# A change to a kernel

A Trainium2 kernel in Tile for eight cores. Each change is traced through the code before it is run; then its result is given, and at the end why.

## The inputs

From the reference program:

~~~python
kernel_name = 'mk_seq_postln_d1_jaxref_r8_814f01'
~~~

The reference program's inputs, by name, type and shape, before any split over the cores:

~~~text
L0_attn_x: bfloat16 [16, 512, 128]
L0_attn_Wq: bfloat16 [128, 1024]
L0_attn_Wk: bfloat16 [128, 1024]
L0_attn_Wv: bfloat16 [128, 1024]
L0_attn_Wg: bfloat16 [128, 1024]
L0_attn_Wo: bfloat16 [1024, 128]
L0_ffn_lin0_w: bfloat16 [128, 128]
L0_ffn_lin0_b: bfloat16 [128]
L0_ffn_swi1_w1: bfloat16 [128, 128]
L0_ffn_swi1_b1: bfloat16 [128]
L0_ffn_swi1_w2: bfloat16 [128, 128]
L0_ffn_swi1_b2: bfloat16 [128]
L0_ffn_gate_w: bfloat16 [8, 128]
L0_ffn_exp_w1: bfloat16 [8, 128, 128]
L0_ffn_exp_w3: bfloat16 [8, 128, 128]
L0_ffn_exp_w2: bfloat16 [8, 128, 128]
L0_ffn_sh_w1: bfloat16 [128, 256]
L0_ffn_sh_w3: bfloat16 [128, 256]
L0_ffn_sh_w2: bfloat16 [256, 128]
L0_ffn_lin1_w: bfloat16 [128, 128]
L0_ffn_lin1_b: bfloat16 [128]
L0_ffn_swi2_w1: bfloat16 [128, 128]
L0_ffn_swi2_b1: bfloat16 [128]
L0_ffn_swi2_w2: bfloat16 [128, 128]
L0_ffn_swi2_b2: bfloat16 [128]
~~~

## The kernel

This version passes the check below.

~~~python
import numpy as np
import ml_dtypes
import concourse.bass as bass
from concourse import mybir
BF = mybir.dt.bfloat16
FH = mybir.dt.float16
F32 = mybir.dt.float32
U16 = mybir.dt.uint16
ALU = mybir.AluOpType
AF = mybir.ActivationFunctionType
T = 512
D = 128
H = 8
G = 4
NC = 4
NE = 8
CORES = ("core_a", "core_b", "hbm")
LOW = (1, 2, 4, 8, 16)
def input_shard_spec():
    return {"L0_attn_x": (CORES, None, None)}
def _tables():
    p = np.arange(128)
    ident = np.eye(128, dtype=np.float32)
    place = np.zeros((128, 4, 128), np.float32)
    for j in range(4):
        place[32 * j:32 * j + 32, j, 32 * j:32 * j + 32] = np.eye(32)
    diag = np.tile(np.eye(32, dtype=np.float32), (4, 1))
    bf = np.concatenate([ident, place.reshape(128, 512), diag], axis=1).astype(ml_dtypes.bfloat16)
    masks = np.zeros((128, len(LOW), 16), np.uint16)
    s = p % 32
    for li, h in enumerate(LOW):
        for j in range(16):
            blk = j // h
            masks[:, li, j] = (s // (2 * h) == blk) & (s % (2 * h) < h)
    return bf, masks.reshape(128, -1)
def kernel(tc, ins, outs):
    nc = tc.nc
    out = outs[0]
    V, S, P, Y = nc.vector, nc.scalar, nc.gpsimd, nc.sync
    MM = nc.tensor.matmul
    tab_bf, tab_m = _tables()
    d_bf = nc.inline_tensor(tab_bf, name="tab_bf")
    d_m = nc.inline_tensor(tab_m, name="tab_m")
    from contextlib import ExitStack
    with ExitStack() as es:
        cp = es.enter_context(tc.sbuf_pool(name="const", bufs=1))
        wp = es.enter_context(tc.sbuf_pool(name="work", bufs=2))
        pp = es.enter_context(tc.psum_pool(name="ps", bufs=2))
        xt = cp.tile([128, 2, NC, D], BF, name="xt")
        xin = ins["L0_attn_x"]
        def load_x(s):
            Y.dma_start(out=xt[:, s], in_=xin[s].rearrange("(c p) d -> p c d", p=128))
        load_x(0)
        tb = cp.tile([128, 128 + 512 + 32], BF, name="tb")
        S.dma_start(out=tb[:], in_=d_bf[:, :])
        mk = cp.tile([128, len(LOW), 16], U16, name="mk")
        ident = tb[:, 0:128]
        place = tb[:, 128:640].rearrange("p (j m) -> p j m", j=4)
        dmask = tb[:, 640:672]
        def load(name, eng, shape=None, pat=None, **kw):
            ap = ins[name]
            if pat:
                src = ap.rearrange(pat, **kw)
            else:
                src = ap[tuple(slice(None) for _ in ap.shape)]
            t = cp.tile(list(src.shape), BF, name="w_" + name)
            eng.dma_start(out=t[:], in_=src)
            return t
        wk = load("L0_attn_Wk", Y)
        wq = load("L0_attn_Wq", S)
        wg = load("L0_attn_Wg", Y)
        S.dma_start(out=mk[:].rearrange("p l j -> p (l j)"), in_=d_m[:, :])
        load_x(1)
        wv = load("L0_attn_Wv", Y)
        wo = load("L0_attn_Wo", S, pat="(h v) d -> v h d", v=128)
        lin0 = load("L0_ffn_lin0_w", Y)
        s1w1 = load("L0_ffn_swi1_w1", Y)
        s1w2 = load("L0_ffn_swi1_w2", Y)
        gw = load("L0_ffn_gate_w", Y)
        ew1 = load("L0_ffn_exp_w1", Y, pat="e d h -> d e h")
        ew3 = load("L0_ffn_exp_w3", Y, pat="e d h -> d e h")
        ew2 = load("L0_ffn_exp_w2", Y, pat="e h d -> h e d")
        shw1 = load("L0_ffn_sh_w1", Y)
        shw3 = load("L0_ffn_sh_w3", Y)
        shw2 = load("L0_ffn_sh_w2", Y, pat="(a h) d -> h a d", h=128)
        lin1 = load("L0_ffn_lin1_w", Y)
        s2w1 = load("L0_ffn_swi2_w1", Y)
        s2w2 = load("L0_ffn_swi2_w2", Y)
        bcol = cp.tile([128, 4], BF, name="bcol")
        for i, n in enumerate(("lin0_b", "swi1_b1", "swi1_b2", "lin1_b")):
            Y.dma_start(out=bcol[:, i:i + 1], in_=ins["L0_ffn_" + n].rearrange("(p o) -> p o", o=1))
        brow = cp.tile([1, 2, D], BF, name="brow")
        for i, n in enumerate(("swi2_b1", "swi2_b2")):
            Y.dma_start(out=brow[:, i, :], in_=ins["L0_ffn_" + n].rearrange("(o d) -> o d", o=1))
        ones = cp.tile([128, 128], BF, name="ones")
        V.memset(ones[:], 1.0)
        mhalf = cp.tile([128, 32], F32, name="mhalf")
        V.memset(mhalf[:], -0.5)
        bcf = cp.tile([128, 4], F32, name="bcf")
        S.activation(bcf[:, 0:1], mhalf[:, 0:1], AF.Sigmoid)
        xT = cp.tile([128, 2, T], BF, name="xT")
        def transpose_x(s):
            tp = pp.tile([128, T], BF, name="tp", tag="low", bufs=2)
            for c in range(NC):
                nc.tensor.transpose(tp[:, c * 128:(c + 1) * 128], xt[:, s, c, :], ident)
            V.tensor_copy(xT[:, s, :], tp[:])
        transpose_x(0)
        wvo = cp.tile([128, H, D], BF, name="wvo")
        def make_wvo():
            wvT = cp.tile([128, H, D], BF, name="wvT")
            for hh in range(2):
                tp = pp.tile([128, T], BF, name="tp", tag="low", bufs=2)
                for j in range(4):
                    h = hh * 4 + j
                    nc.tensor.transpose(tp[:, j * 128:(j + 1) * 128], wv[:, h * 128:(h + 1) * 128], ident)
                V.tensor_copy(wvT[:, hh * 4:hh * 4 + 4, :].rearrange("p h d -> p (h d)"), tp[:])
            for hh in range(2):
                ps = pp.tile([128, 4, D], F32, name="wvops", tag="A", bufs=2)
                for j in range(4):
                    MM(ps[:, j, :], wvT[:, hh * 4 + j, :], wo[:, hh * 4 + j, :], start=True, stop=True)
                V.tensor_copy(wvo[:, hh * 4:hh * 4 + 4, :], ps[:])
        def project(s, gr, st, first):
            q = wp.tile([128, T, G], BF, name="q", bufs=4)
            k = wp.tile([128, T, G], BF, name="k", bufs=4)
            al = wp.tile([128, T, G], FH, name="al", bufs=4)
            sqk = wp.tile([128, T, G], BF, name="sqk", bufs=3)
            sqq = wp.tile([128, T, G], BF, name="sqq", bufs=3)
            st.update(q=q, k=k, al=al, sqk=sqk, sqq=sqq)
            n = 0
            todo = [(k, wk, AF.Copy), (q, wq, AF.Copy), (al, wg, AF.Sigmoid)]
            if not first:
                todo = todo[2:] + todo[:2]
            for dst, w, f in todo:
                for j in range(G):
                    tag = "A" if first and n % 2 else "proj"
                    n += 1
                    ps = pp.tile([128, T], F32, name="proj", tag=tag, bufs=2)
                    h = gr * G + j
                    MM(ps[:], w[:, h * 128:(h + 1) * 128], xT[:, s, :], start=True, stop=True)
                    if first and dst is k:
                        V.tensor_copy(dst[:, :, j], ps[:])
                    else:
                        S.activation(dst[:, :, j], ps[:], f)
                        if not first and dst is not al:
                            S.activation((sqk if dst is k else sqq)[:, :, j], ps[:], AF.Square)
                    if j % 2:
                        yield
        def norms(st, x):
            sq = st["sq" + x]
            ps = pp.tile([128, NC, G], F32, name="ssps", tag="low", bufs=2)
            for c in range(NC):
                for g in range(G):
                    MM(ps[:, c, g:g + 1], sq[:, c * 128:(c + 1) * 128, g], ones[:, 0:1], start=True, stop=True)
            ss = wp.tile([128, NC, G], F32, name="ss" + x)
            V.tensor_scalar(ss[:], ps[:], 1e-24, None, ALU.max)
            r = wp.tile([128, NC, G], F32, name="r" + x)
            P.tensor_tensor(r[:].rearrange("p c g -> p (c g)"), ss[:].rearrange("p c g -> p (c g)"), mhalf[:, 0:NC * G], ALU.pow)
            st["r" + x] = r
        def obank(name, c, tags=("o", "proj")):
            tag = tags[c % 2]
            return pp.tile([128, G, D], F32, name=name, tag=tag, bufs=1 if tag == "o" else 2)
        def values(s, gr, st):
            v = wp.tile([128, NC, G, D], BF, name="v")
            st["v"] = v
            r = st["rk"]
            for c in range(NC):
                ps = obank("vps", c, ("o", "proj") if st["first"] else ("A", "A"))
                MM(ps[:], xT[:, s, c * 128:(c + 1) * 128], wvo[:, gr * G:(gr + 1) * G, :], start=True, stop=True)
                V.tensor_tensor(v[:, c], ps[:], r[:, c, :].unsqueeze(2).to_broadcast([128, G, D]), ALU.mult)
                yield
        def attend(st):
            q, k, al = st["q"], st["k"], st["al"]
            Q = wp.tile([128, T, G], BF, name="Q")
            pw = {1: al}
            for h in (2, 4, 8, 16, 32, 64, 128):
                pw[h] = wp.tile([128, T // h, G], FH, name="P%d" % h)
            ad = wp.tile([128, G, NC, 32], BF, name="ad")
            A = wp.tile([128, G, NC, 128], BF, name="A")
            off = wp.tile([128, G, 6, 128], BF, name="off")
            st.update(A=A, off=off)
            V.tensor_tensor(Q[:], q[:], al[:], ALU.mult)
            for h in (1, 2, 4, 8, 16, 32, 64):
                Pe = pw[h][:].rearrange("p (n two) g -> p n two g", two=2)
                P.tensor_tensor(pw[2 * h][:], Pe[:, :, 0, :], Pe[:, :, 1, :], ALU.mult)
            ps = pp.tile([128, G, NC, 32], F32, name="low0", tag="low", bufs=2)
            for g in range(G):
                for c in range(NC):
                    for j in range(4):
                        t0 = c * 128 + 32 * j
                        MM(ps[32 * j:32 * j + 32, g, c, :], k[:, t0:t0 + 32, g], q[:, t0:t0 + 32, g], start=True, stop=True,
                           tile_position=(0, 32 * j))
            V.tensor_tensor(ad[:].rearrange("p g c j -> p (g c) j"), ps[:].rearrange("p g c j -> p (g c) j"),
                            dmask.unsqueeze(1).to_broadcast([128, G * NC, 32]), ALU.mult)
            yield
            def up(h):
                Pe = pw[h][:].rearrange("p (n two) g -> p n two g", two=2)
                n = T // (2 * h)
                Qv = Q[:].rearrange("p (n two h) g -> p n two h g", two=2, h=h)
                Kv = k[:].rearrange("p (n two h) g -> p n two h g", two=2, h=h)
                q0 = {64: 1, 128: 1}.get(h, 0)
                k1 = {64: 3, 128: 1}.get(h, n)
                if h == 1:
                    V.tensor_tensor(Qv[:, :, 1, 0, :], Qv[:, :, 1, 0, :], Pe[:, :, 0, :], ALU.mult)
                    V.tensor_tensor(Kv[:, :, 0, 0, :], Kv[:, :, 0, 0, :], Pe[:, :, 1, :], ALU.mult)
                else:
                    V.tensor_tensor(Qv[:, q0:, 1, :, :], Qv[:, q0:, 1, :, :],
                                    Pe[:, q0:, 0, :].unsqueeze(2).to_broadcast([128, n - q0, h, G]), ALU.mult)
                    V.tensor_tensor(Kv[:, :k1, 0, :, :], Kv[:, :k1, 0, :, :],
                                    Pe[:, :k1, 1, :].unsqueeze(2).to_broadcast([128, k1, h, G]), ALU.mult)
            if st["first"]:
                P.tensor_tensor(st["sqq"][:], q[:], q[:], ALU.mult)
            for li, h in enumerate(LOW):
                ps = pp.tile([128, G, NC, 16], F32, name="low", tag="low", bufs=2)
                for g in range(G):
                    for c in range(NC):
                        for j in range(4):
                            t0 = c * 128 + 32 * j
                            rhs = Q[:, t0:t0 + 32, g].rearrange("p (n two h) -> p n two h", two=2, h=h)[:, :, 1, :]
                            MM(ps[32 * j:32 * j + 32, g, c, :], k[:, t0:t0 + 32, g], rhs, start=True, stop=True,
                               tile_position=(0, 32 * j))
                n = 16 // h
                adv = ad[:].rearrange("p g c (n two h) -> p (g c) n two h", two=2, h=h)[:, :, :, 1, :]
                V.copy_predicated(
                    adv,
                    mk[:, li, :].rearrange("p (n h) -> p n h", h=h).unsqueeze(1).to_broadcast([128, G * NC, n, h]),
                    ps[:].rearrange("p g c (n h) -> p (g c) n h", h=h))
                up(h)
                if h == 2:
                    norms(st, "k")
                if h == 8:
                    norms(st, "q")
                yield
            dg = []
            for g in range(G):
                ps = pp.tile([128, NC, 128], F32, name="Aps", tag="A", bufs=2)
                for j in range(4):
                    MM(ps[:, :, 32 * j:32 * j + 32], place[:, j, :], ad[:, g], start=(j == 0), stop=True, skip_group_check=True)
                dg.append(ps)
                for c in range(NC):
                    for b in (0, 64):
                        t0 = c * 128 + b
                        MM(ps[b:b + 32, c, b + 32:b + 64], k[:, t0:t0 + 32, g], Q[:, t0 + 32:t0 + 64, g], start=False, stop=True,
                           tile_position=(0, b), skip_group_check=True)
                S.activation(A[:, g], ps[:], AF.Copy)
            up(32)
            yield
            for g2 in range(2):
                ps = pp.tile([128, 2, NC, 64], F32, name="A64", tag="A", bufs=2)
                for gg in range(2):
                    g = g2 * 2 + gg
                    for c in range(NC):
                        t0 = c * 128
                        MM(ps[0:64, gg, c, :], k[:, t0:t0 + 64, g], Q[:, t0 + 64:t0 + 128, g], start=True, stop=True)
                S.activation(A[0:64, 2 * g2:2 * g2 + 2, :, 64:128], ps[0:64], AF.Copy)
            up(64)
            yield
            for g2 in range(2):
                ps = pp.tile([128, 2, 2, 128], F32, name="o128", tag="A", bufs=2)
                for gg in range(2):
                    g = g2 * 2 + gg
                    for b in range(2):
                        t0 = b * 256
                        MM(ps[:, gg, b, :], k[:, t0:t0 + 128, g], Q[:, t0 + 128:t0 + 256, g], start=True, stop=True)
                S.activation(off[:, 2 * g2:2 * g2 + 2, 0:2, :], ps[:], AF.Copy)
            up(128)
            yield
            for g in range(G):
                ps = pp.tile([128, 2, 256], F32, name="o256", tag="A", bufs=2)
                for b in range(2):
                    MM(ps[:, b, :], k[:, b * 128:(b + 1) * 128, g], Q[:, 256:512, g], start=True, stop=True)
                S.activation(off[:, g, 2:6, :].rearrange("p b t -> p (b t)"), ps[:].rearrange("p b t -> p (b t)"), AF.Copy)
            yield
        OFF = {(0, 1): 0, (2, 3): 1, (0, 2): 2, (0, 3): 3, (1, 2): 4, (1, 3): 5}
        def outputs(st, res, c0, c1, tags):
            A, off, v, r = st["A"], st["off"], st["v"], st["rq"]
            for c in range(c0, c1):
                ps = obank("ops", c, tags)
                for g in range(G):
                    for i in range(c + 1):
                        lhsT = A[:, g, c, :] if i == c else off[:, g, OFF[(i, c)], :]
                        MM(ps[:, g, :], lhsT, v[:, i, g, :], start=(i == 0), stop=(i == c))
                ob = wp.tile([128, G, D], BF, name="ob", bufs=5)
                V.tensor_tensor(ob[:], ps[:], r[:, c, :].unsqueeze(2).to_broadcast([128, G, D]), ALU.mult)
                for g in range(G):
                    MM(res[:, c, :], ident, ob[:, g, :], start=False, stop=True, skip_group_check=True)
                yield
        def layernorm(src, dst, n, on_act):
            st = wp.tile([128, NC, 6], F32, name="st", bufs=3)
            mv = wp.tile([128, NC, 2], F32, name="mv", bufs=3)
            for c in range(n):
                V.bn_stats(st[:, c, :], src[:, c, :])
            for c in range(n):
                V.bn_aggr(mv[:, c, :], st[:, c, :])
            ve = wp.tile([128, NC], F32, name="ve", bufs=3)
            V.tensor_scalar(ve[:, 0:n], mv[:, 0:n, 1], 1e-5, None, ALU.add)
            rs = wp.tile([128, NC], F32, name="rs", bufs=3)
            P.tensor_tensor(rs[:, 0:n], ve[:, 0:n], mhalf[:, 0:n], ALU.pow)
            if on_act:
                nm = wp.tile([128, NC], F32, name="nm", bufs=3)
                V.scalar_tensor_tensor(nm[:, 0:n], mv[:, 0:n, 0], -1.0, rs[:, 0:n], ALU.mult, ALU.mult)
            for c in range(n):
                if on_act:
                    S.activation(dst[:, c, :], src[:, c, :], AF.Identity, bias=nm[:, c:c + 1], scale=rs[:, c:c + 1])
                else:
                    V.tensor_scalar(dst[:, c, :], src[:, c, :], mv[:, c, 0:1], rs[:, c:c + 1], ALU.subtract, ALU.mult)
        gwT = cp.tile([128, NE], BF, name="gwT")
        def ffn(x1, n, tags, pool_sc, key):
            N = n * 128
            tb2, tb1, tby = tags
            nb = dict(proj=2, low=2, A=2, o=1, res=1)
            def p2():
                if n <= 2:
                    t = pp.tile([128, 2, N], F32, name="fp2", tag=tb2, bufs=nb[tb2])
                    return t[:, 0, :], t[:, 1, :]
                return [pp.tile([128, N], F32, name="fps%d" % i, tag=tb2, bufs=nb[tb2])[:] for i in range(2)]
            def p1(dt=F32):
                return pp.tile([128, N], dt, name="fp1", tag=tb1, bufs=nb[tb1])
            def wt(name, bufs=2, dt=BF):
                return wp.tile([128, T], dt, name=name, bufs=bufs)[:, 0:N]
            tp = p1(BF)
            for c in range(n):
                nc.tensor.transpose(tp[:, c * 128:(c + 1) * 128], x1[:, c, :], ident)
            x1T = wt("x1T")
            V.tensor_copy(x1T, tp[:])
            a = p1()
            MM(a[:], lin0[:], x1T, start=True, stop=True)
            h0 = wt("h0")
            S.activation(h0, a[:], AF.Identity, bias=bcf[:, 0:1])
            a = p2()
            MM(a[0], s1w1[:], h0, start=True, stop=True)
            MM(a[1], s1w2[:], h0, start=True, stop=True)
            sl = wt("sl", 5)
            S.activation(sl, a[0], AF.Silu, bias=bcf[:, 1:2])
            h1 = wt("h1")
            V.scalar_tensor_tensor(h1, a[1], bcf[:, 2:3], sl, ALU.add, ALU.mult)
            yield
            lg = pp.tile([128, n, NE], F32, name="lg", tag=tb1, bufs=nb[tb1])
            for c in range(n):
                MM(lg[:, c, :], h1[:, c * 128:(c + 1) * 128], gwT[:], start=True, stop=True)
            rt = lambda name, w=NE, dt=F32: wp.tile([128, NC, w], dt, name=name)[:, 0:n, :]
            lgs = rt("lgs")
            V.tensor_copy(lgs, lg[:])
            m8 = rt("m8")
            for c in range(n):
                V.max(m8[:, c, :], lgs[:, c, :])
            dl = rt("dl")
            V.tensor_tensor(dl, lgs, m8[:, :, 0:1].to_broadcast([128, n, NE]), ALU.subtract)
            th = rt("th")
            S.activation(th, dl, AF.Tanh, scale=0.5)
            keep = rt("keep")
            V.tensor_tensor(keep, lgs, m8[:, :, 3:4].to_broadcast([128, n, NE]), ALU.is_ge)
            den = rt("den")
            V.tensor_scalar(den, th, -1.0, 1.0, ALU.mult, ALU.add)
            V.reciprocal(den, den)
            ex = rt("ex")
            V.scalar_tensor_tensor(ex, th, 1.0, den, ALU.add, ALU.mult)
            V.tensor_tensor(ex, ex, keep, ALU.mult)
            sm = wp.tile([128, NC], F32, name="sm")[:, 0:n]
            V.tensor_reduce(sm, ex, mybir.AxisListType.X, ALU.add)
            rc = wp.tile([128, NC], F32, name="rc")[:, 0:n]
            V.reciprocal(rc, sm)
            cw = rt("cw", NE, BF)
            V.tensor_tensor(cw, ex, rc.unsqueeze(2).to_broadcast([128, n, NE]), ALU.mult)
            yield
            y = pp.tile([128, N], F32, name="y", tag=tby, bufs=nb[tby])
            order = [NE, NE + 1] + list(range(NE))
            for k, e in enumerate(order):
                a = p2()
                if e < NE:
                    MM(a[0], ew1[:, e, :], h1, start=True, stop=True)
                    MM(a[1], ew3[:, e, :], h1, start=True, stop=True)
                    w2 = ew2[:, e, :]
                else:
                    b = e - NE
                    MM(a[0], shw1[:, b * 128:(b + 1) * 128], h1, start=True, stop=True)
                    MM(a[1], shw3[:, b * 128:(b + 1) * 128], h1, start=True, stop=True)
                    w2 = shw2[:, b, :]
                sl = wt("sl", 5)
                S.activation(sl, a[0], AF.Silu)
                if e < NE:
                    cb = p1()
                    for c in range(n):
                        MM(cb[:, c * 128:(c + 1) * 128], cw[:, c, e:e + 1].to_broadcast([128, 128]), ident, start=True, stop=True)
                    cs = wt("cs", 4)
                    S.activation(cs, cb[:], AF.Copy)
                m = wt("m", 4)
                V.tensor_tensor(m, a[1], sl, ALU.mult)
                if e < NE:
                    sc = wt("sc", 4)
                    (P if pool_sc(e) else V).tensor_tensor(sc, cs, m, ALU.mult)
                    m = sc
                MM(y[:], w2, m, start=(k == 0), stop=(k == NE + 1))
                yield
            yb = wt("yb")
            S.activation(yb, y[:], AF.Copy)
            a = p1()
            MM(a[:], lin1[:], yb, start=True, stop=True)
            h2 = wt("h2")
            S.activation(h2, a[:], AF.Identity, bias=bcf[:, 3:4])
            a = p2()
            h2v = h2.rearrange("d (p c) -> d p c", c=n)
            x1v = x1T.rearrange("d (p c) -> d p c", c=n)
            for b, w in ((0, s2w1), (1, s2w2)):
                MM(a[b], ones[0:1, :], brow[:, b, :].unsqueeze(1).to_broadcast([1, n, D]), start=True, stop=True, skip_group_check=True)
                for c in range(n):
                    MM(a[b][:, c * 128:(c + 1) * 128], h2v[:, :, c], w[:], start=False, stop=True, skip_group_check=True)
            sl = wt("sl", 5)
            S.activation(sl, a[0], AF.Silu)
            pr = wt("pr")
            V.tensor_tensor(pr, a[1], sl, ALU.mult)
            xr = pp.tile([128, n, D], F32, name="xr", tag=tby, bufs=nb[tby])
            for c in range(n):
                MM(xr[:, c, :], x1v[:, :, c], ident, start=True, stop=True, skip_group_check=True)
            MM(xr[:].rearrange("p c d -> p (c d)"), ident, pr, start=False, stop=True, skip_group_check=True)
            layernorm(xr, fin[key].rearrange("p (c d) -> p c d", d=D), n, False)
            yield
        PARTS = ((0, 0, 4), (1, 0, 2), (1, 2, 2))
        every = [cp.tile([128, 8, n * D], BF, name="every%d" % i) for i, (_, _, n) in enumerate(PARTS)]
        fin = [cp.tile([128, n * D], BF, name="fin%d" % i)[:] for i, (_, _, n) in enumerate(PARTS)]
        def late_setup():
            transpose_x(1)
            yield
            make_wvo()
            yield
            tp = pp.tile([128, T], BF, name="tp", tag="low", bufs=2)
            nc.tensor.transpose(tp[:, 0:NE], gw[:], ident[0:NE, 0:NE])
            V.tensor_copy(gwT[:], tp[:, 0:NE])
            V.tensor_copy(bcf[:], bcol[:])
            yield
        def run(*gens):
            gens = list(gens)
            while gens:
                for g in list(gens):
                    if next(g, gens) is gens:
                        gens.remove(g)
        def chain(*parts):
            for p in parts:
                yield from p()
        def prep(s, gr, st, first=False):
            yield from project(s, gr, st, first)
            if first:
                V.tensor_tensor(st["sqk"][:], st["k"][:], st["k"][:], ALU.mult)
            yield
        def attn(s, gr, st):
            yield from attend(st)
            yield from values(s, gr, st)
        def start_res(s, tag, bufs):
            res = pp.tile([128, NC, D], F32, name="res", tag=tag, bufs=bufs)
            MM(res[:].rearrange("p c d -> p (c d)"), ident, xt[:, s].rearrange("p c d -> p (c d)"), start=True, stop=True,
               skip_group_check=True)
            return res
        def outs_ln(res, sts, c0, c1, x1, tags):
            for a in zip(*[outputs(st, res, c0, c1, tags) for st in sts]):
                yield
            layernorm(res[:, c0:c1], x1[:], c1 - c0, True)
            yield
        def new_x1(n):
            return wp.tile([128, NC, D], BF, name="x1", bufs=3)[:, 0:n, :]
        def send(i):
            s, c0, n = PARTS[i]
            with tc.collective(replica_groups=[list(range(8))], shared_outs=[every[i][:]], sems=1) as cc:
                (recv,) = cc.sems
                cc.remote_dma_broadcast_einops(every[i][:], fin[i], remote_sem=recv, repeat="R p f -> S p R f")
                cc.wait_inc(recv, 16, acquire=[every[i][:]])
            ov = out.rearrange("(r two) (c0 p c) d -> two c0 p r (c d)", two=2, p=128, c=n)[s, c0 // n]
            for hh, eng in ((0, Y), (1, S)):
                eng.dma_start(out=ov[:, 4 * hh:4 * hh + 4], in_=every[i][:, 4 * hh:4 * hh + 4, :])
        sts = [dict(first=i < 2) for i in range(4)]
        def steps(gen, n):
            for _ in range(n):
                if next(gen, gen) is gen:
                    return
                yield
        HALF = 5
        at = [attn(i // 2, i % 2, sts[i]) for i in range(4)]
        run(prep(0, 0, sts[0], True))
        run(steps(at[0], HALF), prep(0, 1, sts[1], True))
        run(late_setup())
        run(at[0], steps(at[1], HALF), prep(1, 0, sts[2]))
        run(at[1], steps(at[2], HALF), prep(1, 1, sts[3]))
        res0 = start_res(0, "res", 1)
        x10 = new_x1(4)
        run(outs_ln(res0, sts[:2], 0, 4, x10, ("o", "proj")))
        run(at[2], at[3], ffn(x10, 4, ("proj", "o", "res"), lambda e: True, 0))
        res1 = start_res(1, "A", 2)
        xa, xb = new_x1(2), new_x1(2)
        run(outs_ln(res1, sts[2:], 0, 2, xa, ("low", "low")))
        run(outs_ln(res1, sts[2:], 2, 4, xb, ("low", "low")))
        send(0)
        run(ffn(xa, 2, ("low", "A", "res"), lambda e: e % 2, 1),
            ffn(xb, 2, ("proj", "o", "A"), lambda e: e % 2, 2))
        send(1)
        send(2)
~~~

## The check

Each version is built for the chip and then run in the instruction-level simulator with its race detector on. The run must end, and the outputs must be finite and agree with the reference within bounds. A version can fail by a data race, a semaphore race, a deadlock, NaN or inf, wrong values, a read of memory that it has not written, or a refusal by the build. The simulator fills memory that was never written with NaN and refuses most reads of bytes that still belong to an earlier tile. Tile gives a tile its slot at its first write; tiles of one tag take their slots in the order in which the code first writes them, while other ready work may be reordered; a deadlock over slots is found when the kernel is built.

## Change 1, to the kernel above

~~~diff
--- before.py
+++ after.py
@@ -129,7 +129,7 @@
             n = 0
             todo = [(k, wk, AF.Copy), (q, wq, AF.Copy), (al, wg, AF.Sigmoid)]
             if not first:
-                todo = todo[2:] + todo[:2]
+                todo = todo[2:] + [todo[1], todo[0]]
             for dst, w, f in todo:
                 for j in range(G):
                     tag = "A" if first and n % 2 else "proj"
@@ -143,6 +143,18 @@
                         S.activation(dst[:, :, j], ps[:], f)
                         if not first and dst is not al:
                             S.activation((sqk if dst is k else sqq)[:, :, j], ps[:], AF.Square)
+                    if j % 2:
+                        yield
+                if dst is q and not first:
+                    norms(st, "q")
+            if not first:
+                rb = wp.tile([128, NC, G], BF, name="rb")
+                V.tensor_copy(rb[:], st["rq"][:])
+                for j in range(G):
+                    ps = pp.tile([128, T], F32, name="rqb", tag="proj", bufs=2)
+                    for c in range(NC):
+                        MM(ps[:, c * 128:(c + 1) * 128], rb[:, c, j:j + 1].to_broadcast([128, 128]), ident, start=True, stop=True)
+                    V.tensor_tensor(q[:, :, j], q[:, :, j], ps[:], ALU.mult)
                     if j % 2:
                         yield
         def norms(st, x):
@@ -168,6 +180,7 @@
                 MM(ps[:], xT[:, s, c * 128:(c + 1) * 128], wvo[:, gr * G:(gr + 1) * G, :], start=True, stop=True)
                 V.tensor_tensor(v[:, c], ps[:], r[:, c, :].unsqueeze(2).to_broadcast([128, G, D]), ALU.mult)
                 yield
+        OFF = {(0, 1): 0, (2, 3): 1, (0, 2): 2, (0, 3): 3, (1, 2): 4, (1, 3): 5}
         def attend(st):
             q, k, al = st["q"], st["k"], st["al"]
             Q = wp.tile([128, T, G], BF, name="Q")
@@ -227,9 +240,11 @@
                 up(h)
                 if h == 2:
                     norms(st, "k")
-                if h == 8:
+                if h == 8 and st["first"]:
                     norms(st, "q")
                 yield
+            yield from values(st["s"], st["gr"], st)
+            res = st.get("res")
             dg = []
             for g in range(G):
                 ps = pp.tile([128, NC, 128], F32, name="Aps", tag="A", bufs=2)
@@ -254,6 +269,13 @@
                 S.activation(A[0:64, 2 * g2:2 * g2 + 2, :, 64:128], ps[0:64], AF.Copy)
             up(64)
             yield
+            v = st["v"]
+            def acc(c, lhsT, i):
+                MM(res[:, c, :], lhsT, v[:, i, g, :], start=False, stop=True, skip_group_check=True)
+            if res is not None:
+                for c in range(NC):
+                    for g in range(G):
+                        acc(c, A[:, g, c, :], c)
             for g2 in range(2):
                 ps = pp.tile([128, 2, 2, 128], F32, name="o128", tag="A", bufs=2)
                 for gg in range(2):
@@ -264,13 +286,22 @@
                 S.activation(off[:, 2 * g2:2 * g2 + 2, 0:2, :], ps[:], AF.Copy)
             up(128)
             yield
+            if res is not None:
+                for c in (1, 3):
+                    for g in range(G):
+                        acc(c, off[:, g, OFF[(c - 1, c)], :], c - 1)
             for g in range(G):
                 ps = pp.tile([128, 2, 256], F32, name="o256", tag="A", bufs=2)
                 for b in range(2):
                     MM(ps[:, b, :], k[:, b * 128:(b + 1) * 128, g], Q[:, 256:512, g], start=True, stop=True)
                 S.activation(off[:, g, 2:6, :].rearrange("p b t -> p (b t)"), ps[:].rearrange("p b t -> p (b t)"), AF.Copy)
             yield
-        OFF = {(0, 1): 0, (2, 3): 1, (0, 2): 2, (0, 3): 3, (1, 2): 4, (1, 3): 5}
+            if res is not None:
+                for c in (2, 3):
+                    for g in range(G):
+                        for i in range(2):
+                            acc(c, off[:, g, OFF[(i, c)], :], i)
+                yield
         def outputs(st, res, c0, c1, tags):
             A, off, v, r = st["A"], st["off"], st["v"], st["rq"]
             for c in range(c0, c1):
@@ -308,11 +339,14 @@
             N = n * 128
             tb2, tb1, tby = tags
             nb = dict(proj=2, low=2, A=2, o=1, res=1)
+            cnt = [0]
             def p2():
-                if n <= 2:
-                    t = pp.tile([128, 2, N], F32, name="fp2", tag=tb2, bufs=nb[tb2])
-                    return t[:, 0, :], t[:, 1, :]
-                return [pp.tile([128, N], F32, name="fps%d" % i, tag=tb2, bufs=nb[tb2])[:] for i in range(2)]
+                if n > 2:
+                    return [pp.tile([128, N], F32, name="fps%d" % i, tag=tb2, bufs=nb[tb2])[:] for i in range(2)]
+                tag = tb2[cnt[0] % len(tb2)]
+                cnt[0] += 1
+                t = pp.tile([128, 2, N], F32, name="fp2", tag=tag, bufs=nb[tag])
+                return t[:, 0, :], t[:, 1, :]
             def p1(dt=F32):
                 return pp.tile([128, N], dt, name="fp1", tag=tb1, bufs=nb[tb1])
             def wt(name, bufs=2, dt=BF):
@@ -408,7 +442,7 @@
             S.activation(sl, a[0], AF.Silu)
             pr = wt("pr")
             V.tensor_tensor(pr, a[1], sl, ALU.mult)
-            xr = pp.tile([128, n, D], F32, name="xr", tag=tby, bufs=nb[tby])
+            xr = pp.tile([128, n, D], F32, name="xr", tag=tb1, bufs=nb[tb1])
             for c in range(n):
                 MM(xr[:, c, :], x1v[:, :, c], ident, start=True, stop=True, skip_group_check=True)
             MM(xr[:].rearrange("p c d -> p (c d)"), ident, pr, start=False, stop=True, skip_group_check=True)
@@ -442,8 +476,8 @@
                 V.tensor_tensor(st["sqk"][:], st["k"][:], st["k"][:], ALU.mult)
             yield
         def attn(s, gr, st):
+            st.update(s=s, gr=gr)
             yield from attend(st)
-            yield from values(s, gr, st)
         def start_res(s, tag, bufs):
             res = pp.tile([128, NC, D], F32, name="res", tag=tag, bufs=bufs)
             MM(res[:].rearrange("p c d -> p (c d)"), ident, xt[:, s].rearrange("p c d -> p (c d)"), start=True, stop=True,
@@ -481,13 +515,14 @@
         res0 = start_res(0, "res", 1)
         x10 = new_x1(4)
         run(outs_ln(res0, sts[:2], 0, 4, x10, ("o", "proj")))
+        res1 = start_res(1, "low", 2)
+        sts[2]["res"] = sts[3]["res"] = res1
         run(at[2], at[3], ffn(x10, 4, ("proj", "o", "res"), lambda e: True, 0))
-        res1 = start_res(1, "A", 2)
         xa, xb = new_x1(2), new_x1(2)
-        run(outs_ln(res1, sts[2:], 0, 2, xa, ("low", "low")))
-        run(outs_ln(res1, sts[2:], 2, 4, xb, ("low", "low")))
+        layernorm(res1[:, 0:2], xa, 2, True)
+        layernorm(res1[:, 2:4], xb, 2, True)
         send(0)
-        run(ffn(xa, 2, ("low", "A", "res"), lambda e: e % 2, 1),
-            ffn(xb, 2, ("proj", "o", "A"), lambda e: e % 2, 2))
+        run(ffn(xa, 2, (("low", "proj"), "A", "res"), lambda e: e % 2, 1),
+            ffn(xb, 2, (("proj", "low"), "A", "o"), lambda e: e % 2, 2))
         send(1)
         send(2)
~~~

### Trace

1. Hunks in order.
 - `todo[2:] + [todo[1], todo[0]]`: for groups with `first` false, the projection order becomes al, q, k.
 - After q, `norms(st, "q")` now runs inside `project`. It touches tag `low` and the work tiles `ssq` and `rq`. New tile `rb`, new PSUM tiles `rqb` in tag `proj`, and an in-place multiply of `q`.
 - `OFF` moves above `attend`.
 - `norms(st,"q")` at h == 8 is kept only for `first`. `values` is called inside `attend` after the LOW loop, and `res = st.get("res")` follows it.
 - `acc` adds matmuls into `res` after A64, after o128 and after o256.
 - `p2` rotates over a tuple of tags, `xr` moves to `tb1`, and `attn` records `s` and `gr`.
 - `res1` moves to tag `low`, before the run of at[2] and at[3]. `outputs` is dropped for sts[2:], and the FFN tags change.

2. Names and closures. `acc` uses `g`, a local of `attend` rebound by each `for g in range(G)` around the calls, so it sees the current value. `norms` sits later in `kernel` than `project`, but generators run only after all definitions. `st["s"]` is set by `st.update(s=s, gr=gr)` before `attend` starts. No name is unbound.

3. Arithmetic of the new scaling. For `rqb`, lhsT is `rb[:, c, j:j+1]` broadcast to 128 columns and rhs is `ident`. The output at (m, n) is the sum over t of rb[t]·ident[t, n] = rb[n]. Each row therefore holds the per-token factor, and `q[:, :, j]` times it gives normalised q. `sqq` is the Square of the projection PSUM, taken before the scaling. `low0`, Q and everything derived from them see scaled q, so dropping the multiply of `outputs` is right. Rounding `rb` to bf16 is of the same order as q's own rounding.

4. Coverage of `acc`. The diagonal gives (c, c) for c = 0..3, after both A64 copies. Then c in (1, 3) takes OFF[(0,1)] = 0 and OFF[(2,3)] = 1, the slots o128 filled. Then c in (2, 3) with i = 0, 1 takes slots 2, 3, 4 and 5, which o256 filled as b-major pairs. Together these are all ten causal blocks. `start_res` writes the whole bank with start=True, and by the Trainium skill's PSUM page later matmuls without `first_mm` add where the bit is set. The sums stay valid while `res1` keeps its bank to itself.

5. Does `res1` pin `low` fatally? Tag `low` has two slots, and `res1` holds one until the layernorms. In that run at[2] (from li = 4) and at[3] each write a `low` tile and consume it by `copy_predicated` or `tensor_scalar` before the next is emitted. The FFN with n = 4 uses proj, o and res. One free slot suffices for each in turn.

6. `values` moved: is `wvo` ready? at[0] runs HALF = 5 steps first: low0, then li = 0..3. It reaches `values` only in the run after `late_setup`, which writes `wvo`. `rk` comes at h == 2. This closes.

7. The slots of `rq`. `r = wp.tile([128, NC, G], F32, name="r" + x)` takes the pool's default, `bufs=2`. Each `rq` lives until its last reader. For sts[0] and sts[1] that is still `outputs`: `V.tensor_tensor(ob[:], ps[:], r[:, c, :]...)` with c = 0..3, emitted in `run(outs_ln(res0, ...))`.
 First writes, run by hand:
 - rq0: at[0], step 5 (li = 3, h == 8), in `run(steps(at[0], HALF), prep(0, 1, ...))`. First slot.
 - rq1: at[1], step 5, in `run(at[0], steps(at[1], HALF), prep(1, 0, sts[2]))`. Second slot.
 - rq2: same run, prep(1, 0). Steps 1 and 2 are al, steps 3 and 4 are q, and step 5 calls `norms(st, "q")`, after at[1] in round 5. This is a third tile of the tag, with rq0 and rq1 both live.
 So the `pow` writing rq2 must wait until rq0 is released, which follows the last `ob` multiply of sts[0].

8. Was that wait already there, harmlessly? In the passing code rq2 is first written in `steps(at[2], HALF)`, also before `outs_ln(res0, ...)`. It too must wait for rq0, but its only reader is `outputs` of sts[2], which comes later anyway. Nothing that `outputs` of sts[0] needs hangs on rq2, so other ready work proceeds. The question is whether the new readers of rq2 change that.

9. The new readers: `V.tensor_copy(rb[:], st["rq"][:])`, then `MM(ps[...], rb[:, c, j:j+1]..., ident, ...)`, the first write of a tile `rqb` in tag `proj`, `bufs=2`. That matmul cannot run before rq2 exists. Tiles of one tag are first written in code order, so every later `proj` tile waits behind the `rqb` tiles of prep(1, 0).
 Later `proj` tiles include those of prep(1, 1), of at[1]'s `values` for odd c, and of `obank("ops", c, ("o", "proj"))` for c = 1 and c = 3 in `outs_ln(res0, ...)`.
 The chain: rq2 needs rq0's slot or rq1's. rq0 is released after `ob` for c = 3 of sts[0]. That reads an `ops` tile in `proj`. That tile may be written only after `rqb` of prep(1, 0), which reads `rb`, which reads rq2. rq1 gives no way out, since `outputs` of sts[1] uses `proj` for the same c values. The cycle is closed.

10. Could reordering escape it? Moving ready work does not change the order of first writes within `proj`, and `rb` has no other source than rq2. If all `r` tiles shared one tag, there would be still fewer slots. The cycle holds on every schedule.

11. Remaining places, briefly. `p2` with a tuple gives pairs of [128, 256] fp32, 2 KiB, one bank. With n = 4 the string branch is taken first. `xr` in `o` for n = 4 follows the lin1 tile, read by the `h2` activation before it. PSUM stays at 2+2+2+1+1 = 8 banks. No fault appears here.

12. Weighing. Arithmetic, coverage and bank use hold. The slot cycle through two-buffer `rq` and tag `proj` is certain and is met at scheduling, before any simulation. The forecast is a deadlock found by the build.

Verdict before the run: it deadlocks (chance of passing: 4 in 100).

### Result

The version deadlocked.

~~~text
concourse.bass_interp.DeadlockException: Deadlock detected!
Tile rq_1227 (needed by I-1228, InstTensorTensor from kernel.py::169) is waiting for a slot of tag 'rq' (without tag= or offset=, a tile's tag is its name) of pool 'work' (bufs=2); all of that tag's slots are held by rq_1206, rq_644.
Tile ops_2120 (needed by I-2121, InstMatmult from kernel.py::312) is waiting for a slot of tag 'o' of pool 'ps' (bufs=1); all of that tag's slots are held by ops_2101.
Tile vps_2583 (needed by I-2584, InstMatmult from kernel.py::180) is waiting for a slot of tag 'A' of pool 'ps' (bufs=2); all of that tag's slots are held by vps_2380, vps_2481.
If the tiles on a line above must be live at the same time, raise bufs= for their tag or give some of them another tag.
Core 0, ins I-1326, InstTensorCopy from kernel.py::152 deadlocked waiting for instruction I-1228, InstTensorTensor from kernel.py::169 to complete in instruction I-1326
Core 0, ins I-1328, InstMatmult from kernel.py::156 deadlocked waiting for instruction I-1326, InstTensorCopy from kernel.py::152 to complete in instruction I-1328
Core 0, ins I-1329, InstMatmult from kernel.py::156 deadlocked waiting for instruction I-1326, InstTensorCopy from kernel.py::152 to complete in instruction I-1329
Core 0, ins I-1329, InstMatmult from kernel.py::156 deadlocked waiting for instruction I-1328, InstMatmult from kernel.py::156 to start in instruction I-1329
Core 0, ins I-1330, InstMatmult from kernel.py::156 deadlocked waiting for instruction I-1328, InstMatmult from kernel.py::156 to start in instruction I-1330
Core 0, ins I-1331, InstMatmult from kernel.py::156 deadlocked waiting for instruction I-1330
~~~

## Trying a fix

Steps 7 to 9 found this cycle: `rq_1227` is the third `rq` under `bufs=2`, held by `rq_1206` and `rq_644`, and I-1326 waits on its writer, I-1228. The repair tried here supplies a slot independent of `outputs`: the `r` tile itself gets `bufs=4`.

~~~diff
--- before.py
+++ after.py
@@ -166,5 +166,5 @@
             ss = wp.tile([128, NC, G], F32, name="ss" + x)
             V.tensor_scalar(ss[:], ps[:], 1e-24, None, ALU.max)
-            r = wp.tile([128, NC, G], F32, name="r" + x)
+            r = wp.tile([128, NC, G], F32, name="r" + x, bufs=4)
             P.tensor_tensor(r[:].rearrange("p c g -> p (c g)"), ss[:].rearrange("p c g -> p (c g)"), mhalf[:, 0:NC * G], ALU.pow)
             st["r" + x] = r
~~~

Four `rq` tiles are made, so none waits for `outputs`, and the `rqb` tiles can pass through `proj`. The two further lines should clear as well: `ops` and `vps` tiles are consumed in program order. The cost is 256 bytes per partition, against roughly 210784 of about 212,800 in use by a hand count. The remaining risk is a hidden fault around `res1`, which leaves `low` one slot, or in the sums; each `low` tile is consumed before the next. Chance of passing: 87 in 100.

The patched version passed the check.

The run confirms that more `r` slots let the kernel build and pass; it was not run on a chip. The patch cures the fault for the check and keeps the whole change. The hand count of SBUF space was not tested beyond the fit. The patch gives up 256 bytes per partition, half of them for `rk`, whose lifetimes did not need them. `bufs=3` would do by the code, since the third `rq` is released after the `rb` copy; no run tested that.

## Why change 1 failed

The deciding rule is in the check's text: tiles of one tag are first written in code order, and each needs a free slot. The passing kernel also had two slots and a third `rq` before `outs_ln(res0, ...)`. It was protected because only the third group's own `outputs`, later, read that tile, so no `proj` tile that the first two groups needed hung on it.

On a chip. The build stops while the instructions are being ordered, so no program exists and nothing reaches a chip.

The trace in hindsight. The forecast was right, and by the real cause. Steps 7 and 9 decided it, and they hold. The message also lists waits on tags `o` and `A`, which the trace did not predict; with only the `r` slots raised the patched version passes, so they were consequences of the same cycle. Step 5 leaves out one reader: the `low0` tile of at[3] is consumed by `V.tensor_tensor`, not by `copy_predicated` or `tensor_scalar`, which does not change its count. The doubts of steps 5 and 11, `res1` in `low` and the new FFN tags, are settled as harmless in the simulator, since the patched version keeps both.

To carry over. When a change gives a tile readers that feed a shared tag, count the tiles of its own tag still live at its first write, and check whether their last readers need later tiles of that shared tag.
